# Pair sums and their low parts moved from Vector to GpSimd, with filter preparation and the group normalisations rescheduled inside the job loop

A Trainium2 kernel in raw Bass, reviewed for correctness before it was run.

## The reference

~~~python
import numpy as np
import jax
import jax.numpy as jnp
def _softmax(x, axis=-1):
    return jax.nn.softmax(x, axis=axis)
def _gelu(x):
    return jax.nn.gelu(x, approximate=True)
def _silu(x):
    return jax.nn.silu(x)
def _sigmoid(x):
    return jax.nn.sigmoid(x)
def _layernorm(x, axis=-1, eps=1e-05):
    m = jnp.mean(x, axis=axis, keepdims=True)
    v = jnp.var(x, axis=axis, keepdims=True)
    return (x - m) / jnp.sqrt(v + eps)
def _scatter_add(tgt, idx, src, axis=0):
    return tgt.at[idx].add(src)
def _segment_sum(src, seg, n):
    return jax.ops.segment_sum(src, seg, n)
kernel_name = 'mk_conv_preact_d2_conv_nchw384_r2_940166'
def setup_inputs(seed: int=0):
    np.random.seed(seed)
    _w = jnp.asarray
    def _rec_inputs():
        import jax
        import jax.numpy as jnp
        _gk = jax.random.key(seed)
        x = -0.0001476 + 0.9999 * jax.random.normal(jax.random.fold_in(_gk, 1), (32, 192, 56, 56), jnp.float32)
        return x
    x = _rec_inputs()
    def _L0_conv_setup():
        import jax, jax.numpy as jnp
        import numpy as np
        DIM = 192
        KERNEL = 31
        PAD = KERNEL // 2
        key = jax.random.key(seed)
        k1, k2 = jax.random.split(key)
        x = jax.random.normal(k1, (32, DIM, 56, 56), dtype=jnp.float32)
        weight = jax.random.normal(k2, (DIM, 1, KERNEL, KERNEL), dtype=jnp.float32)
        bias_term = jnp.zeros((DIM,), dtype=jnp.float32)
        return {'x': x, 'weight': weight, 'bias_term': bias_term}
    _L0_conv_all = _L0_conv_setup()
    _L0_conv_in = {k: v for k, v in _L0_conv_all.items() if k in ('weight', 'bias_term')}
    del _L0_conv_all
    def _L1_conv_setup():
        import jax, jax.numpy as jnp
        import numpy as np
        from jax import lax
        PLANES = 192
        N_POINTS = 4
        KERNEL_SIZE = 11
        INIT_RADIUS = 2.0 * (2.0 / KERNEL_SIZE)
        def _make_kernels(weight_coord, radius, weights):
            K = KERNEL_SIZE
            lin = jnp.linspace(-1.0, 1.0, K)
            gy, gx = jnp.meshgrid(lin, lin, indexing='ij')
            kernel_coord = jnp.stack([gy, gx], axis=0).reshape(2, K * K)
            diff = weight_coord[:, :, None, :] - kernel_coord.T[None, None, :, :]
            diff = jnp.transpose(diff, (0, 1, 3, 2)).reshape(1, N_POINTS, 2, K, K)
            d = jax.nn.relu(1.0 - jnp.abs(diff).sum(axis=2) / radius)
            kernels = jnp.matmul(weights, d.reshape(1, N_POINTS, K * K)).reshape(PLANES, K, K)
            kernels = jnp.flip(jnp.transpose(kernels, (0, 2, 1)), axis=1)
            return kernels
        key = jax.random.key(seed)
        k1, k2, k3 = jax.random.split(key, 3)
        x = jax.random.normal(k1, (16, PLANES, 32, 32), dtype=jnp.float32)
        weight_coord = jnp.clip(0.2 * jax.random.normal(k2, (1, N_POINTS, 2), dtype=jnp.float32), -1.0, 1.0)
        radius = jnp.full((1, N_POINTS, 1, 1), INIT_RADIUS, dtype=jnp.float32)
        weights = 0.02 * jax.random.normal(k3, (1, PLANES, N_POINTS), dtype=jnp.float32)
        return {'x': x, 'weight_coord': weight_coord, 'radius': radius, 'weights': weights}
    _L1_conv_all = _L1_conv_setup()
    _L1_conv_in = {k: v for k, v in _L1_conv_all.items() if k in ('weight_coord', 'radius', 'weights')}
    del _L1_conv_all
    return {'x': x, 'L0_conv_weight': _L0_conv_in['weight'], 'L0_conv_bias_term': _L0_conv_in['bias_term'], 'L1_conv_weight_coord': _L1_conv_in['weight_coord'], 'L1_conv_radius': _L1_conv_in['radius'], 'L1_conv_weights': _L1_conv_in['weights']}
def reference(x, L0_conv_weight, L0_conv_bias_term, L1_conv_weight_coord, L1_conv_radius, L1_conv_weights):
    import jax
    import jax.numpy as jnp
    def _L0_conv_ref(x, weight, bias_term):
        import jax, jax.numpy as jnp
        import numpy as np
        DIM = 192
        KERNEL = 31
        PAD = KERNEL // 2
        out = jax.lax.conv_general_dilated(x, weight, window_strides=(1, 1), padding=[(PAD, PAD), (PAD, PAD)], dimension_numbers=('NCHW', 'OIHW', 'NCHW'), feature_group_count=DIM)
        return out + bias_term[None, :, None, None]
    def _L1_conv_ref(x, weight_coord, radius, weights):
        import jax, jax.numpy as jnp
        import numpy as np
        from jax import lax
        PLANES = 192
        N_POINTS = 4
        KERNEL_SIZE = 11
        INIT_RADIUS = 2.0 * (2.0 / KERNEL_SIZE)
        def _make_kernels(weight_coord, radius, weights):
            K = KERNEL_SIZE
            lin = jnp.linspace(-1.0, 1.0, K)
            gy, gx = jnp.meshgrid(lin, lin, indexing='ij')
            kernel_coord = jnp.stack([gy, gx], axis=0).reshape(2, K * K)
            diff = weight_coord[:, :, None, :] - kernel_coord.T[None, None, :, :]
            diff = jnp.transpose(diff, (0, 1, 3, 2)).reshape(1, N_POINTS, 2, K, K)
            d = jax.nn.relu(1.0 - jnp.abs(diff).sum(axis=2) / radius)
            kernels = jnp.matmul(weights, d.reshape(1, N_POINTS, K * K)).reshape(PLANES, K, K)
            kernels = jnp.flip(jnp.transpose(kernels, (0, 2, 1)), axis=1)
            return kernels
        kernels = _make_kernels(weight_coord, radius, weights)
        pad = KERNEL_SIZE // 2
        out = lax.conv_general_dilated(x, kernels[:, None, :, :], window_strides=(1, 1), padding=[(pad, pad), (pad, pad)], dimension_numbers=('NCHW', 'OIHW', 'NCHW'), feature_group_count=PLANES)
        return out
    def _gn(v, G=32, eps=1e-05):
        B_, C_, H_, W_ = v.shape
        g = v.reshape(B_, G, C_ // G, H_, W_)
        m = jnp.mean(g, axis=(2, 3, 4), keepdims=True)
        s = jnp.var(g, axis=(2, 3, 4), keepdims=True)
        return ((g - m) / jnp.sqrt(s + eps)).reshape(v.shape)
    def _ln_c(v, eps=1e-06):
        m = jnp.mean(v, axis=1, keepdims=True)
        s = jnp.var(v, axis=1, keepdims=True)
        return (v - m) / jnp.sqrt(s + eps)
    def _ln_t(v, eps=1e-05):
        m = jnp.mean(v, axis=-1, keepdims=True)
        s = jnp.var(v, axis=-1, keepdims=True)
        return (v - m) / jnp.sqrt(s + eps)
    def _to_tokens(v):
        B_, C_, H_, W_ = v.shape
        return v.reshape(B_, C_, H_ * W_).transpose(0, 2, 1)
    def _from_tokens(t, like):
        B_, C_, H_, W_ = like.shape
        return t.transpose(0, 2, 1).reshape(B_, C_, H_, W_)
    x = x + _L0_conv_ref(_gn(x), L0_conv_weight, L0_conv_bias_term)
    x = x + _L1_conv_ref(_gn(x), L1_conv_weight_coord, L1_conv_radius, L1_conv_weights)
    return x
_drawn_inputs = setup_inputs
def setup_inputs(seed=0):
    import zlib
    import numpy as np
    out = dict(_drawn_inputs(seed))
    spreads = {'L0_conv_bias_term': (0.0, 2.0), 'L1_conv_radius': (0.3636363744735718, 0.6)}
    factors = {'L1_conv_weight_coord': 43.915, 'L1_conv_weights': 30.854}
    for name, (base, spread) in spreads.items():
        noise = np.random.default_rng([zlib.crc32(name.encode()), seed]).standard_normal(out[name].shape)
        drawn = base * np.exp(spread * noise) if base else spread * noise
        out[name] = jnp.asarray(drawn.astype(out[name].dtype))
    for name, factor in factors.items():
        out[name] = (out[name] * factor).astype(out[name].dtype)
    return out
~~~

## The kernel before

This version passed the check below.

~~~python
from contextlib import ExitStack
import concourse.bass as bass
from concourse import mybir
ALU = mybir.AluOpType
ACT = mybir.ActivationFunctionType
AX_X = mybir.AxisListType.X
F32 = mybir.dt.float32
F32R = mybir.dt.float32r
P = 128
B, C, H, W = 32, 192, 56, 56
GROUPS = 32
CG = C // GROUPS
BANDS = 4
HB = 16
HB_LAST = H - (BANDS - 1) * HB
RUN = HB * W
HALF = RUN // 2
HALVES = H * W // HALF
M = 2 * H
JW = W // 2
N = JW * B
BANK = 512
JH = JW // 2
N_OP = (2 * JH + JH + 1) * B
CP = 96
CT = C // CP
K1, K2 = 31, 11
POINTS = 4
EPS = 1e-5
X_RING = 4
H_RING = 3
P_RING = 2
T_RING = 2
AHEAD = 2
SLOTS = 2 * CG
NORM_STEPS = 24
class Filter:
    def __init__(self, K):
        self.K = K
        self.pad = K // 2
        self.top = (self.pad + 1) // 2
        self.D = 2 * self.top + 1
        near = range(-self.top - 1, self.top + 1)
        self.evens = [m for m in near if abs(2 * m) <= self.top]
        self.odds = [m for m in near if abs(2 * m + 1) <= self.top]
        self.sums = [m for m in near if m in self.evens or m in self.odds]
        self.base = 2 * self.sums[0]
        self.width = 2 * len(self.sums)
        self.L = self.D + len(self.sums)
        self.half = 2 * self.L
        self.row = 2 * self.half
        self.block = H * self.row
        self.windows = []
        for q in range(BANDS):
            first, last = HB * q, min(H, HB * q + HB) - 1
            self.windows.append((max(0, first - self.pad), min(H - 1, last + self.pad) + 1))
        self.margin = HB - 1
        self.rows = K + 2 * self.margin
        self.padded = self.rows * self.row
        self.pitch = (self.rows - self.margin) * self.row
    def taps(self, parity_in, parity_out):
        column = (parity_in - parity_out + self.pad) % 2
        shift = (column - parity_in + parity_out - self.pad) // 2
        return column, shift - self.base, len(range(column, self.K, 2))
    def products(self):
        return [
            (0, 0, JH, JH + 1, [(m, 2 * m + self.top) for m in self.evens]),
            (JH, 0, JH, JH, [(m, 2 * m + 1 + self.top) for m in self.odds]),
            (2 * JH, -1, JH + 1, JH, [(m, self.D + m - self.sums[0]) for m in self.sums]),
        ]
def job(i, s):
    if isinstance(i, int) and i == 0:
        return s
    if isinstance(i, int) and i == GROUPS:
        return SLOTS * i - SLOTS + s
    return i * SLOTS + (s - CG)
def slots(i):
    if isinstance(i, int) and i == 0:
        return range(CG)
    if isinstance(i, int) and i == GROUPS:
        return range(CG, SLOTS)
    return range(SLOTS)
def ring(i, s, size):
    return job(i if isinstance(i, int) else 1, s) % size
def later(i, s, k):
    s += k
    if isinstance(i, int) and i == 0:
        return (i, s) if s < CG else (1, s - CG)
    if s < SLOTS:
        return i, s
    if isinstance(i, int) and i == GROUPS:
        return None
    if isinstance(i, int) and i == GROUPS - 1:
        return GROUPS, s - SLOTS + CG
    return i + 1, s - SLOTS
def positive(value):
    return not isinstance(value, int) or value > 0
def conv_norm_kernel(nc, x, weight1, bias, coord, radius, weight2, out):
    f1, f2 = Filter(K1), Filter(K2)
    with ExitStack() as ctx:
        def sb(name, shape, dt=F32):
            return ctx.enter_context(nc.sbuf_tensor(name, shape, dt))
        def sem(name):
            return ctx.enter_context(nc.semaphore(name))
        raw = sb("raw", [P, X_RING, CG * RUN])
        scratch = sb("scratch", [P, RUN])
        xt = sb("xt", [P, B + N + B])
        xs = sb("xs", [P, (JH + 1) * B])
        x_hi = sb("x_hi", [P, H_RING, N_OP], F32R)
        x_lo = sb("x_lo", [P, H_RING, N_OP], F32R)
        p0 = sb("p0", [P, (JH + 1) * B])
        p1 = sb("p1", [P, JH * B])
        yt = sb("yt", [P, N])
        toep1 = sb("toep1", [P, T_RING, f1.block], F32R)
        toep2 = sb("toep2", [P, T_RING, f2.block], F32R)
        bias_all = sb("bias_all", [P, C])
        part1 = sb("part1", [P, 2, CG, 6])
        part2 = sb("part2", [P, 2, CG, 6])
        norm1 = sb("norm1", [P, 2])
        norm2 = sb("norm2", [P, 2])
        agg = sb("agg", [P, 2, 2])
        halves = sb("halves", [B, 2, HALVES])
        halves_tmp = sb("halves_tmp", [B, 2, HALVES])
        small = sb("small", [B, 8])
        w2_src = sb("w2_src", [CP, CT, POINTS])
        coord_all = sb("coord_all", [CP, POINTS * 2])
        radius_all = sb("radius_all", [CP, POINTS])
        lin = sb("lin", [CP, 2, K2])
        dist = sb("dist", [CP, 2, K2])
        dist_raw = sb("dist_raw", [CP, 2, K2])
        hat = sb("hat", [CP, K2 * K2])
        taps2 = sb("taps2", [CP, CT, K2 * K2])
        acc = ctx.enter_context(nc.psum_tensor("acc", [P, P_RING, 3, BANK], F32))
        padded1 = nc.dram_tensor("padded1", [C, 2, f1.padded], F32)
        padded2 = nc.dram_tensor("padded2", [C, 2, f2.padded], F32)
        x_landed = sem("x_landed")
        w_landed = sem("w_landed")
        params_landed = sem("params_landed")
        toep1_landed = [sem(f"toep1_landed{k}") for k in range(T_RING)]
        toep2_landed = [sem(f"toep2_landed{k}") for k in range(T_RING)]
        bufs_zeroed = sem("bufs_zeroed")
        toep_zeroed = sem("toep_zeroed")
        taps_chain = sem("taps_chain")
        taps_laid = sem("taps_laid")
        w_hi_ready = sem("w_hi_ready")
        w_lo_ready = sem("w_lo_ready")
        padded_stored = sem("padded_stored")
        parts1_ready = sem("parts1_ready")
        parts2_ready = sem("parts2_ready")
        norm_chain = sem("norm_chain")
        var_ready = sem("var_ready")
        std_ready = sem("std_ready")
        xn_ready = sem("xn_ready")
        xt_ready = sem("xt_ready")
        xs_ready = sem("xs_ready")
        hi_ready = sem("hi_ready")
        lo_ready = sem("lo_ready")
        conv_done = sem("conv_done")
        p01_done = sem("p01_done")
        p01_copied = sem("p01_copied")
        even_ready = sem("even_ready")
        odd_rest_ready = sem("odd_rest_ready")
        odd_ready = sem("odd_ready")
        y_ready = sem("y_ready")
        residual_added = sem("residual_added")
        out_stored = sem("out_stored")
        x_dram = x.rearrange("b (g c) h w -> b g c (h w)", c=CG)
        out_dram = out.rearrange("b (g c) h w -> b g c (h w)", c=CG)
        spare = raw[0:CP, 1:X_RING, :].rearrange("p g n -> p (g n)")
        area_size = f1.pitch + f1.padded
        area = spare[:, 0:area_size]
        w1_src = spare[:, area_size:area_size + CT * K1 * K1].rearrange("p (t n) -> p t n", t=CT)
        work_start = area_size + CT * K1 * K1
        work_size = K1 * 2 * f1.width
        def work(f, e):
            start = work_start + e * work_size
            return spare[:, start:start + f.K * 2 * f.width].rearrange("p (k o d) -> p k o d", o=2, d=f.width)
        def work_sums(f):
            start = work_start + 2 * work_size
            return spare[:, start:start + f.K * f.width].rearrange("p (k o d) -> p k o d", o=2, d=f.width // 2)
        def padded(f, place):
            return area[:, place * f.pitch:place * f.pitch + f.padded]
        def padded_rows(f, place, part):
            rows = padded(f, place).rearrange("p (r o e m) -> p r o e m", o=2, e=2, m=f.L)
            return rows[:, f.margin:f.margin + f.K, :, part, :]
        STAGES = [[(f1, 0, 0)], [(f1, 1, 0)], [(f2, 0, 0), (f2, 1, 2)]]
        LAID = [2 * sum(len(x) for x in STAGES[:k + 1]) for k in range(len(STAGES))]
        def x0_x1(tile):
            return tile.rearrange("p (j s b) -> p s j b", s=2, b=B)
        def apart(tile):
            return tile[:, 0:N].rearrange("p (s j b) -> p s j b", s=2, b=B)
        def raw_channel(g, c):
            return raw[:, g % X_RING, c * RUN:(c + 1) * RUN]
        def band_rows(q):
            return HB if q < BANDS - 1 else HB_LAST
        def raw_band(g, q, c0, c1):
            return raw[B * q:B * q + B, g % X_RING, c0 * RUN:c1 * RUN].rearrange(
                "p (c n) -> p c n", n=RUN)[:, :, 0:band_rows(q) * W]
        def dram_band(images, g, q, c0, c1):
            return images[:, g, c0:c1, q * RUN:q * RUN + band_rows(q) * W]
        def blocks(tile):
            return tile.rearrange("p (h j e) -> p j h e", h=HB, e=2)
        block = ctx.enter_context(nc.Block())
        @block.sync
        def _(sp):
            def load_x(g):
                for q in range(BANDS):
                    sp.dma_start(raw_band(g, q, 0, CG), dram_band(x_dram, g, q, 0, CG)).then_inc(x_landed, 16)
            def load_toeplitz(m, place, f, padded, toep, landed):
                for q in range(BANDS):
                    (lo, hi), rows = f.windows[q], band_rows(q)
                    first = HB - rows
                    src = bass.AP(padded, m * (2 * f.padded) + (lo - HB * q + f.pad + first) * f.row,
                                  [[f.row, rows], [f.padded, 2], [1, (hi - lo) * f.row]])
                    sp.dma_start(toep[2 * (HB * q + first):2 * HB * (q + 1), place, lo * f.row:hi * f.row].bitcast(F32), src
                                 ).then_inc(landed[place], 16)
            def load_toeplitz1(m, place):
                load_toeplitz(m, place, f1, padded1, toep1, toep1_landed)
            def load_toeplitz2(m, place):
                load_toeplitz(m, place, f2, padded2, toep2, toep2_landed)
            def store(g, c0, c1):
                for q in range(BANDS):
                    sp.dma_start(dram_band(out_dram, g, q, c0, c1), raw_band(g, q, c0, c1)).then_inc(out_stored, 16)
            sp.dma_start(w1_src, weight1.rearrange("(t p) o h w -> p t (o h w)", p=CP)).then_inc(w_landed, 16)
            load_x(0)
            sp.dma_start(w2_src[:], weight2.rearrange("o (t p) n -> p t (o n)", p=CP)).then_inc(params_landed, 16)
            sp.dma_start(coord_all[:], coord.rearrange("o n e -> o (n e)").to_broadcast([CP, POINTS * 2])).then_inc(params_landed, 16)
            sp.dma_start(radius_all[:], radius.rearrange("o n a b -> o (n a b)").to_broadcast([CP, POINTS])).then_inc(params_landed, 16)
            sp.dma_start(bias_all[:], bias.rearrange("(o c) -> o c", o=1).to_broadcast([P, C])).then_inc(params_landed, 16)
            for k, stage in enumerate(STAGES):
                sp.wait_ge(w_lo_ready, 2 * LAID[k])
                for f, t, place in stage:
                    target = padded1 if f is f1 else padded2
                    for e in range(2):
                        sp.dma_start(target[t * CP:(t + 1) * CP, e, :], padded(f, place + e)).then_inc(padded_stored, 16)
                sp.wait_ge(padded_stored, 16 * LAID[k])
                if k == 0:
                    sp.wait_ge(toep_zeroed, 2)
                    for m in range(T_RING):
                        load_toeplitz1(m, m)
            sp.wait_ge(x_landed, 16 * BANDS)
            load_x(1)
            for m in range(T_RING):
                load_toeplitz2(m, m)
            def iteration(i):
                for s in slots(i):
                    n = job(i, s)
                    if positive(n):
                        sp.wait_ge(conv_done, n)
                    if 1 <= s <= CG and not (isinstance(i, int) and (i == GROUPS or i * CG + s + 1 >= C)):
                        load_toeplitz1(i * CG + (s + 1), (s + 1) % T_RING)
                    if s == 0 and isinstance(i, int) and i == 1:
                        load_toeplitz1(CG + 1, 1)
                    if s == 0 and not (isinstance(i, int) and i < 2):
                        load_toeplitz2(i * CG - (CG - 1), 1)
                    if s > CG and not (isinstance(i, int) and (i - 1) * CG + s - CG + 1 >= C):
                        load_toeplitz2(i * CG + (s - 2 * CG + 1), (s - CG + 1) % T_RING)
                    if s == 1 and not (isinstance(i, int) and i < 2):
                        sp.wait_ge(residual_added, job(i, 0))
                        store(i - 2, CG // 2, CG)
                    if s == 2 and not (isinstance(i, int) and i + 2 >= GROUPS):
                        if positive(i - 1):
                            sp.wait_ge(out_stored, (i - 1) * (16 * BANDS * 2))
                        sp.wait_ge(x_landed, (i + 2) * (16 * BANDS))
                        load_x(i + 2)
                    if s == SLOTS - 2:
                        sp.wait_ge(residual_added, job(i, s - 2) + 1)
                        store(i - 1, 0, CG // 2)
            iteration(0)
            iteration(1)
            with sp.Fori(2, GROUPS - 2) as i:
                iteration(i)
            iteration(GROUPS - 2)
            iteration(GROUPS - 1)
            sp.wait_ge(conv_done, job(GROUPS, CG))
            sp.wait_ge(residual_added, job(GROUPS, CG))
            store(GROUPS - 2, CG // 2, CG)
            load_toeplitz2(C - CG + 1, 1)
            iteration(GROUPS)
            sp.wait_ge(residual_added, SLOTS * GROUPS)
            store(GROUPS - 1, CG // 2, CG)
            sp.wait_ge(out_stored, 16 * BANDS * 2 * GROUPS)
        @block.gpsimd
        def _(pool):
            nc.gpsimd.memset(toep1[:].bitcast(F32), 0.0).then_inc(toep_zeroed, 1)
            nc.gpsimd.memset(toep2[:].bitcast(F32), 0.0).then_inc(toep_zeroed, 1)
            def combine(i, s):
                n = job(i, s)
                pool.wait_ge(p01_copied, n * 2 + 2)
                if positive(n):
                    pool.wait_ge(y_ready, n)
                nc.gpsimd.tensor_tensor(x0_x1(yt[:])[:, 0], p0[:, 0:JH * B].rearrange("p (j b) -> p j b", b=B),
                                        p1[:].rearrange("p (j b) -> p j b", b=B), ALU.add).then_inc(even_ready, 1)
                pool.wait_ge(even_ready, n + 1)
                nc.gpsimd.tensor_tensor(p1[:], p0[:, B:(JH + 1) * B], p1[:], ALU.add).then_inc(odd_rest_ready, 1)
            def iteration(i):
                for s in slots(i):
                    combine(i, s)
            iteration(0)
            with pool.Fori(1, GROUPS - 1) as i:
                iteration(i)
            iteration(GROUPS - 1)
            iteration(GROUPS)
        @block.scalar
        def _(act):
            def high_part(i, s):
                n = job(i, s)
                act.wait_ge(xs_ready, n + 1)
                if positive(n - (H_RING - 1)):
                    act.wait_ge(conv_done, n - (H_RING - 1))
                h = ring(i, s, H_RING)
                nc.scalar.activation(apart(x_hi[:, h, :]), x0_x1(xt[:, B:B + N]), ACT.Copy).then_inc(hi_ready, 1)
                nc.scalar.activation(x_hi[:, h, N:N_OP], xs[:], ACT.Copy).then_inc(hi_ready, 1)
            def copy_products(i, s):
                n = job(i, s)
                act.wait_ge(p01_done, n + 1)
                if positive(n):
                    act.wait_ge(odd_ready, n)
                acc_n = acc[:, ring(i, s, P_RING)]
                nc.scalar.activation(p0[:], acc_n[:, 0, 0:(JH + 1) * B], ACT.Copy).then_inc(p01_copied, 1)
                nc.scalar.activation(p1[:], acc_n[:, 1, 0:JH * B], ACT.Copy).then_inc(p01_copied, 1)
            def root(f):
                act.wait_ge(var_ready, f + 1)
                nc.scalar.activation(small[:, 5:6], small[:, 4:5], ACT.Sqrt).then_inc(std_ready, 1)
            def filters_high(k):
                done = LAID[k] - 2 * len(STAGES[k])
                if k > 0:
                    act.wait_ge(padded_stored, 16 * done)
                for f, t, place in STAGES[k]:
                    for e in range(2):
                        done += 1
                        act.wait_ge(taps_laid, done)
                        dst = padded_rows(f, place + e, 0).bitcast(F32R)
                        first = -f.top - f.base
                        nc.scalar.activation(dst[:, :, :, 0:f.D], work(f, e)[:, :, :, first:first + f.D], ACT.Copy
                                             ).then_inc(w_hi_ready, 1)
                        nc.scalar.activation(dst[:, :, :, f.D:f.L], work_sums(f), ACT.Copy).then_inc(w_hi_ready, 1)
            filters_high(0)
            root(0)
            for s in range(AHEAD):
                high_part(0, s)
            filters_high(1)
            filters_high(2)
            def iteration(i):
                for s in slots(i):
                    after = later(i, s, AHEAD)
                    if after:
                        high_part(*after)
                    copy_products(i, s)
                    if isinstance(i, int) and i == 0:
                        if s == CG - 1 - AHEAD:
                            root(1)
                        if s == CG - 1:
                            root(2)
                    elif s == SLOTS - 1 - AHEAD and not (isinstance(i, int) and i == GROUPS):
                        root(i * 2 + 1)
                        if not (isinstance(i, int) and i == GROUPS - 1):
                            root(i * 2 + 2)
            iteration(0)
            with act.Fori(1, GROUPS - 1) as i:
                iteration(i)
            iteration(GROUPS - 1)
            iteration(GROUPS)
        @block.vector
        def _(dve):
            def normalisation(f, g, parts, parts_ready, norm):
                done = [0]
                def link(ins):
                    done[0] += 1
                    ins.then_inc(norm_chain, 1)
                def settle():
                    dve.wait_ge(norm_chain, f * NORM_STEPS + done[0])
                dve.wait_ge(parts_ready, (g + 1) * (2 * CG))
                nc.vector.memset(small[:, 1:2], 0.0)
                link(nc.vector.bn_aggr(agg[:, 0, :], parts[:, 0].rearrange("p c k -> p (c k)")))
                link(nc.vector.bn_aggr(agg[0:B * (BANDS - 1), 1, :],
                                       parts[0:B * (BANDS - 1), 1].rearrange("p c k -> p (c k)")))
                settle()
                for k in range(HALVES):
                    q = k // 2
                    link(nc.vector.tensor_copy(halves[:, :, k], agg[B * q:B * q + B, k % 2, :]))
                settle()
                link(nc.vector.tensor_reduce(small[:, 0:1], halves[:, 0, :], AX_X, ALU.add))
                settle()
                link(nc.vector.tensor_scalar(small[:, 6:7], small[:, 0:1], 1.0 / HALVES, None, ALU.mult))
                settle()
                link(nc.vector.tensor_scalar(halves_tmp[:, 0, :], halves[:, 0, :], small[:, 6:7], None, ALU.subtract))
                settle()
                link(nc.vector.tensor_tensor(halves_tmp[:, 1, :], halves_tmp[:, 0, :], halves_tmp[:, 0, :], ALU.mult))
                settle()
                link(nc.vector.tensor_tensor(halves_tmp[:, 0, :], halves_tmp[:, 1, :], halves[:, 1, :], ALU.add))
                settle()
                link(nc.vector.tensor_reduce(small[:, 3:4], halves_tmp[:, 0, :], AX_X, ALU.add))
                settle()
                nc.vector.tensor_scalar(small[:, 4:5], small[:, 3:4], 1.0 / HALVES, EPS, ALU.mult, ALU.add).then_inc(var_ready, 1)
                dve.wait_ge(std_ready, f + 1)
                link(nc.vector.reciprocal(small[:, 7:8], small[:, 5:6]))
                settle()
                link(nc.vector.tensor_tensor(small[:, 0:1], small[:, 7:8], small[:, 7:8], ALU.mult))
                settle()
                link(nc.vector.tensor_tensor(small[:, 3:4], small[:, 0:1], small[:, 4:5], ALU.mult))
                settle()
                link(nc.vector.tensor_scalar(small[:, 0:1], small[:, 3:4], -0.5, 1.5, ALU.mult, ALU.add))
                settle()
                link(nc.vector.tensor_tensor(small[:, 7:8], small[:, 7:8], small[:, 0:1], ALU.mult))
                settle()
                for q in range(BANDS):
                    link(nc.vector.tensor_copy(norm[B * q:B * q + B, :], small[:, 6:8]))
                settle()
                assert done[0] == NORM_STEPS
            def statistics(parts, parts_ready, g, c):
                for k in range(2):
                    held = P if k == 0 else B * (BANDS - 1)
                    nc.vector.bn_stats(parts[0:held, k, c, :], raw_channel(g, c)[0:held, k * HALF:(k + 1) * HALF]
                                       ).then_inc(parts_ready, 1)
            def prepare(i, s):
                n = job(i, s)
                g, c = (i, s) if s < CG else (i - 1, s - CG)
                norm = norm1 if s < CG else norm2
                if positive(n):
                    dve.wait_ge(xt_ready, n)
                if positive(n - AHEAD):
                    dve.wait_ge(residual_added, n - AHEAD)
                nc.vector.tensor_scalar(scratch[:], raw_channel(g, c), norm[:, 0:1], norm[:, 1:2],
                                        ALU.subtract, ALU.mult).then_inc(xn_ready, 1)
                dve.wait_ge(xn_ready, n + 1)
                if positive(n):
                    dve.wait_ge(lo_ready, n * 2)
                nc.vector.transpose(xt[:, B:B + N].rearrange("p (j b) -> p j b", b=B),
                                    blocks(scratch[:])[:, :, ::-1, :]).then_inc(xt_ready, 1)
                dve.wait_ge(xt_ready, n + 1)
                pairs = xt[:].rearrange("p (j s b) -> p s j b", s=2, b=B)
                nc.vector.tensor_tensor(xs[:].rearrange("p (j b) -> p j b", b=B), pairs[:, 0], pairs[:, 1], ALU.add
                                        ).then_inc(xs_ready, 1)
            def low_part(i, s):
                n = job(i, s)
                h = ring(i, s, H_RING)
                dve.wait_ge(hi_ready, n * 2 + 2)
                nc.vector.tensor_tensor(apart(x_lo[:, h, :]), x0_x1(xt[:, B:B + N]),
                                        apart(x_hi[:, h, :].bitcast(F32)), ALU.subtract).then_inc(lo_ready, 1)
                nc.vector.tensor_tensor(x_lo[:, h, N:N_OP], xs[:], x_hi[:, h, N:N_OP].bitcast(F32), ALU.subtract
                                        ).then_inc(lo_ready, 1)
            def finish(i, s, prepared):
                n = job(i, s)
                g, c = (i, s) if s < CG else (i - 1, s - CG)
                dve.wait_ge(conv_done, n + 1)
                dve.wait_ge(odd_rest_ready, n + 1)
                nc.vector.tensor_tensor(x0_x1(yt[:])[:, 1],
                                        acc[:, ring(i, s, P_RING), 2, 0:JH * B].rearrange("p (j b) -> p j b", b=B),
                                        p1[:].rearrange("p (j b) -> p j b", b=B), ALU.subtract).then_inc(odd_ready, 1)
                dve.wait_ge(odd_ready, n + 1)
                dve.wait_ge(xt_ready, prepared)
                if positive(n):
                    dve.wait_ge(residual_added, n)
                nc.vector.transpose(blocks(scratch[:]), yt[:].rearrange("p (j b) -> p j b", b=B)).then_inc(y_ready, 1)
                dve.wait_ge(y_ready, n + 1)
                if s < CG:
                    nc.vector.scalar_tensor_tensor(raw_channel(g, c), scratch[:], bias_all[:, bass.ds(g * CG + c, 1)],
                                                   raw_channel(g, c), ALU.add, ALU.add).then_inc(residual_added, 1)
                else:
                    nc.vector.tensor_tensor(raw_channel(g, c), scratch[:], raw_channel(g, c), ALU.add
                                            ).then_inc(residual_added, 1)
            nc.vector.memset(area, 0.0).then_inc(bufs_zeroed, 1)
            nc.vector.memset(spare[:, work_start:work_start + 2 * work_size], 0.0).then_inc(bufs_zeroed, 1)
            nc.vector.memset(xt[:, 0:B], 0.0).then_inc(bufs_zeroed, 1)
            nc.vector.memset(xt[:, B + N:], 0.0).then_inc(bufs_zeroed, 1)
            nc.vector.memset(raw[B * (BANDS - 1):P].rearrange("p g (c n) -> p (g c) n", n=RUN)[:, :, HALF:RUN], 0.0
                             ).then_inc(bufs_zeroed, 1)
            nc.vector.memset(acc[B * (BANDS - 1):P], 0.0).then_inc(bufs_zeroed, 1)
            dve.wait_ge(bufs_zeroed, 6)
            steps = [0]
            def step(ins):
                steps[0] += 1
                ins.then_inc(taps_chain, 1)
                dve.wait_ge(taps_chain, steps[0])
            def taps_11x11():
                for k in range(K2):
                    at = -1.0 + 2.0 * k / (K2 - 1)
                    nc.vector.memset(lin[:, 0, k:k + 1], at)
                    step(nc.vector.memset(lin[:, 1, K2 - 1 - k:K2 - k], at))
                dve.wait_ge(params_landed, 16 * 4)
                step(nc.vector.reciprocal(radius_all[:], radius_all[:]))
                for p in range(POINTS):
                    for axis in range(2):
                        step(nc.vector.tensor_scalar(dist_raw[:, axis, :], lin[:, axis, :],
                                                     coord_all[:, 2 * p + axis:2 * p + axis + 1], None, ALU.subtract))
                    step(nc.vector.scalar_tensor_tensor(dist[:], dist_raw[:], -1.0, dist_raw[:], ALU.mult, ALU.max))
                    grid = hat[:].rearrange("p (h w) -> p h w", w=K2)
                    step(nc.vector.tensor_tensor(grid, dist[:, 0, :].unsqueeze(1).to_broadcast([CP, K2, K2]),
                                                 dist[:, 1, :].unsqueeze(2).to_broadcast([CP, K2, K2]), ALU.add))
                    step(nc.vector.tensor_scalar(hat[:], hat[:], radius_all[:, p:p + 1], -1.0, ALU.mult, ALU.mult))
                    step(nc.vector.tensor_scalar(hat[:], hat[:], 1.0, 0.0, ALU.add, ALU.max))
                    for t in range(CT):
                        if p == 0:
                            step(nc.vector.tensor_scalar(taps2[:, t, :], hat[:], w2_src[:, t, p:p + 1], None, ALU.mult))
                        else:
                            step(nc.vector.scalar_tensor_tensor(taps2[:, t, :], hat[:], w2_src[:, t, p:p + 1], taps2[:, t, :],
                                                                ALU.mult, ALU.add))
            def filters_low(k):
                done = LAID[k] - 2 * len(STAGES[k])
                if k > 0:
                    dve.wait_ge(padded_stored, 16 * done)
                if k == 2:
                    step(nc.vector.memset(area[:, 0:3 * f2.pitch + f2.padded], 0.0))
                    step(nc.vector.memset(spare[:, work_start:work_start + 2 * work_size], 0.0))
                for f, t, place in STAGES[k]:
                    taps = (w1_src if f is f1 else taps2)[:, t, :].rearrange("p (h w) -> p h w", w=f.K)
                    for e in range(2):
                        done += 1
                        for o in range(2):
                            column, first, count = f.taps(e, o)
                            step(nc.vector.tensor_copy(work(f, e)[:, :, o, first:first + count],
                                                       taps[:, ::-1, column:column + 2 * count - 1:2]))
                        pairs = work(f, e).rearrange("p k o (m s) -> p k o s m", s=2)
                        for o in range(2):
                            step(nc.vector.tensor_tensor(work_sums(f)[:, :, o, :], pairs[:, :, o, 0, :],
                                                         pairs[:, :, o, 1, :], ALU.add))
                        nc.vector.memset(small[:, 2:3], 0.0).then_inc(taps_laid, 1)
                        dve.wait_ge(w_hi_ready, 2 * done)
                        low, high = padded_rows(f, place + e, 1).bitcast(F32R), padded_rows(f, place + e, 0)
                        first = -f.top - f.base
                        nc.vector.tensor_tensor(low[:, :, :, 0:f.D], work(f, e)[:, :, :, first:first + f.D],
                                                high[:, :, :, 0:f.D], ALU.subtract).then_inc(w_lo_ready, 1)
                        nc.vector.tensor_tensor(low[:, :, :, f.D:f.L], work_sums(f), high[:, :, :, f.D:f.L], ALU.subtract
                                                ).then_inc(w_lo_ready, 1)
                        dve.wait_ge(w_lo_ready, 2 * done)
            dve.wait_ge(w_landed, 16)
            filters_low(0)
            dve.wait_ge(x_landed, 16 * BANDS)
            for c in range(CG):
                statistics(part1, parts1_ready, 0, c)
            normalisation(0, 0, part1, parts1_ready, norm1)
            for s in range(AHEAD):
                prepare(0, s)
                low_part(0, s)
            taps_11x11()
            filters_low(1)
            filters_low(2)
            def iteration(i):
                peeled = isinstance(i, int)
                for s in slots(i):
                    after = later(i, s, AHEAD)
                    if s == 0 and not (peeled and (i == 0 or i >= GROUPS - 1)):
                        dve.wait_ge(x_landed, (i + 2) * (16 * BANDS))
                    if after:
                        prepare(*after)
                    if peeled and i == 0:
                        if s == CG - 1 - AHEAD:
                            dve.wait_ge(x_landed, 16 * BANDS * 2)
                            for c in range(CG):
                                statistics(part1, parts1_ready, 1, c)
                            normalisation(1, 1, part1, parts1_ready, norm1)
                    elif not (peeled and i >= GROUPS - 1):
                        if s < CG:
                            statistics(part1, parts1_ready, i + 1, s)
                    if s == SLOTS - 1 - AHEAD and not (peeled and i == GROUPS):
                        normalisation(i * 2 + 1, i, part2, parts2_ready, norm2)
                        if not (peeled and i == GROUPS - 1):
                            normalisation(i * 2 + 2, i + 1, part1, parts1_ready, norm1)
                    n = job(i, s)
                    finish(i, s, min(n + 1 + AHEAD, SLOTS * GROUPS) if isinstance(n, int) else n + (1 + AHEAD))
                    if s < CG:
                        dve.wait_ge(residual_added, job(i, s) + 1)
                    if after:
                        low_part(*after)
                    if s < CG:
                        statistics(part2, parts2_ready, i, s)
                    if peeled and i == 0 and s == CG - 1:
                        normalisation(2, 0, part2, parts2_ready, norm2)
            iteration(0)
            with dve.Fori(1, GROUPS - 1) as i:
                iteration(i)
            iteration(GROUPS - 1)
            iteration(GROUPS)
        @block.tensor
        def _(pe):
            def toeplitz(toep, f, place, part, k):
                return bass.AP(toep, place * f.block + part * f.L + k, [[T_RING * f.block, P], [f.half, M]])
            def convolve(i, s, f, toep, place):
                h, p = ring(i, s, H_RING), ring(i, s, P_RING)
                for bank, (start, j_in, n_in, n_out, matrices) in enumerate(f.products()):
                    matrices = sorted(matrices, key=lambda x: abs(x[0]))
                    for m, k in matrices:
                        j0, j1 = max(0, j_in - m), min(n_out, j_in + n_in - m)
                        dst = acc[0:M, p, bank, j0 * B:j1 * B]
                        cols = slice((start + j0 + m - j_in) * B, (start + j1 + m - j_in) * B)
                        for part, src in ((0, x_hi), (0, x_lo), (1, x_hi)):
                            last = nc.tensor.matmul(dst, toeplitz(toep, f, place, part, k), src[:, h, cols],
                                                    start=(m == 0 and part == 0 and src is x_hi),
                                                    stop=(m == matrices[-1][0] and part == 1), skip_group_check=True)
                    if bank == 1:
                        last.then_inc(p01_done, 1)
                return last
            def iteration(i):
                for s in slots(i):
                    n = job(i, s)
                    pe.wait_ge(lo_ready, n * 2 + 2)
                    if positive(n + 1 - P_RING):
                        pe.wait_ge(odd_ready, n + 1 - P_RING)
                    if s < CG:
                        pe.wait_ge(toep1_landed[s % T_RING], i * (16 * BANDS * CG // T_RING) + 16 * BANDS * (s // T_RING + 1))
                        last = convolve(i, s, f1, toep1, s % T_RING)
                    else:
                        c = s - CG
                        pe.wait_ge(toep2_landed[c % T_RING],
                                   (i - 1) * (16 * BANDS * CG // T_RING) + 16 * BANDS * (c // T_RING + 1))
                        last = convolve(i, s, f2, toep2, c % T_RING)
                    last.then_inc(conv_done, 1)
            iteration(0)
            with pe.Fori(1, GROUPS - 1) as i:
                iteration(i)
            iteration(GROUPS - 1)
            iteration(GROUPS)
_INS = ["x", "L0_conv_weight", "L0_conv_bias_term", "L1_conv_weight_coord", "L1_conv_radius", "L1_conv_weights"]
def kernel(**inputs):
    import numpy as _np
    import concourse.bacc as _bacc
    from concourse.bass_utils import run_bass_kernel_spmd as _run
    nc = _bacc.Bacc("TRN2", target_bir_lowering=False, num_devices=1)
    arrays, args = {}, []
    for name in _INS:
        a = _np.ascontiguousarray(inputs[name])
        arrays[f"in_{name}_dram"] = a
        args.append(nc.dram_tensor(f"in_{name}_dram", a.shape, mybir.dt.from_np(a.dtype), kind="ExternalInput").ap())
    out = nc.dram_tensor("out_0_dram", (B, C, H, W), F32, kind="ExternalOutput").ap()
    conv_norm_kernel(nc, *args, out)
    r = _run(nc, [arrays], core_ids=[0])
    return r.results[0]["out_0_dram"]
~~~

## The change

The change takes load off the Vector engine. The pair sums `xs` and their low part are now formed on GpSimd, and the tensor engine starts the first two products of a channel before the sums are ready, waiting on the new `lo_sums_ready` only before the third.

Filter stages 1 and 2 move out of the start-up path into the first two jobs, so convolution begins once the first half of the 31x31 filters is stored. The normalisations at slots 0 and 5 now run several jobs before their results are needed, and ScalarE drains products before it splits the next input.

~~~diff
--- before.py
+++ after.py
@@ -154,8 +154,9 @@
         xt_ready = sem("xt_ready")
         xs_ready = sem("xs_ready")
         hi_ready = sem("hi_ready")
         lo_ready = sem("lo_ready")
+        lo_sums_ready = sem("lo_sums_ready")
         conv_done = sem("conv_done")
         p01_done = sem("p01_done")
         p01_copied = sem("p01_copied")
         even_ready = sem("even_ready")
@@ -226,30 +227,34 @@
             sp.dma_start(w2_src[:], weight2.rearrange("o (t p) n -> p t (o n)", p=CP)).then_inc(params_landed, 16)
             sp.dma_start(coord_all[:], coord.rearrange("o n e -> o (n e)").to_broadcast([CP, POINTS * 2])).then_inc(params_landed, 16)
             sp.dma_start(radius_all[:], radius.rearrange("o n a b -> o (n a b)").to_broadcast([CP, POINTS])).then_inc(params_landed, 16)
             sp.dma_start(bias_all[:], bias.rearrange("(o c) -> o c", o=1).to_broadcast([P, C])).then_inc(params_landed, 16)
-            for k, stage in enumerate(STAGES):
+            def store_filters(k):
                 sp.wait_ge(w_lo_ready, 2 * LAID[k])
-                for f, t, place in stage:
+                for f, t, place in STAGES[k]:
                     target = padded1 if f is f1 else padded2
                     for e in range(2):
                         sp.dma_start(target[t * CP:(t + 1) * CP, e, :], padded(f, place + e)).then_inc(padded_stored, 16)
                 sp.wait_ge(padded_stored, 16 * LAID[k])
-                if k == 0:
-                    sp.wait_ge(toep_zeroed, 2)
-                    for m in range(T_RING):
-                        load_toeplitz1(m, m)
-            sp.wait_ge(x_landed, 16 * BANDS)
-            load_x(1)
+            store_filters(0)
+            sp.wait_ge(toep_zeroed, 2)
             for m in range(T_RING):
-                load_toeplitz2(m, m)
+                load_toeplitz1(m, m)
             def iteration(i):
                 for s in slots(i):
                     n = job(i, s)
                     if positive(n):
                         sp.wait_ge(conv_done, n)
                     if 1 <= s <= CG and not (isinstance(i, int) and (i == GROUPS or i * CG + s + 1 >= C)):
                         load_toeplitz1(i * CG + (s + 1), (s + 1) % T_RING)
+                    if isinstance(i, int) and i == 0 and s in (1, 2):
+                        store_filters(s)
+                        if s == 2:
+                            sp.wait_ge(x_landed, 16 * BANDS)
+                            load_x(1)
+                            for m in range(T_RING):
+                                load_toeplitz2(m, m)
+                            continue
                     if s == 0 and isinstance(i, int) and i == 1:
                         load_toeplitz1(CG + 1, 1)
                     if s == 0 and not (isinstance(i, int) and i < 2):
                         load_toeplitz2(i * CG - (CG - 1), 1)
@@ -257,9 +262,9 @@
                         load_toeplitz2(i * CG + (s - 2 * CG + 1), (s - CG + 1) % T_RING)
                     if s == 1 and not (isinstance(i, int) and i < 2):
                         sp.wait_ge(residual_added, job(i, 0))
                         store(i - 2, CG // 2, CG)
-                    if s == 2 and not (isinstance(i, int) and i + 2 >= GROUPS):
+                    if s == (4 if isinstance(i, int) and i == 0 else 2) and not (isinstance(i, int) and i + 2 >= GROUPS):
                         if positive(i - 1):
                             sp.wait_ge(out_stored, (i - 1) * (16 * BANDS * 2))
                         sp.wait_ge(x_landed, (i + 2) * (16 * BANDS))
                         load_x(i + 2)
@@ -292,11 +297,33 @@
                 nc.gpsimd.tensor_tensor(x0_x1(yt[:])[:, 0], p0[:, 0:JH * B].rearrange("p (j b) -> p j b", b=B),
                                         p1[:].rearrange("p (j b) -> p j b", b=B), ALU.add).then_inc(even_ready, 1)
                 pool.wait_ge(even_ready, n + 1)
                 nc.gpsimd.tensor_tensor(p1[:], p0[:, B:(JH + 1) * B], p1[:], ALU.add).then_inc(odd_rest_ready, 1)
+            def add_pairs(i, s):
+                n = job(i, s)
+                pool.wait_ge(xt_ready, n + 1)
+                if positive(n):
+                    pool.wait_ge(lo_sums_ready, n)
+                pairs = xt[:].rearrange("p (j s b) -> p s j b", s=2, b=B)
+                nc.gpsimd.tensor_tensor(xs[:].rearrange("p (j b) -> p j b", b=B), pairs[:, 0], pairs[:, 1], ALU.add
+                                        ).then_inc(xs_ready, 1)
+            def low_sums(i, s):
+                n = job(i, s)
+                h = ring(i, s, H_RING)
+                pool.wait_ge(hi_ready, n * 2 + 2)
+                nc.gpsimd.tensor_tensor(x_lo[:, h, N:N_OP], xs[:], x_hi[:, h, N:N_OP].bitcast(F32), ALU.subtract
+                                        ).then_inc(lo_sums_ready, 1)
+            for s in range(AHEAD):
+                add_pairs(0, s)
+                low_sums(0, s)
             def iteration(i):
                 for s in slots(i):
+                    after = later(i, s, AHEAD)
+                    if after:
+                        add_pairs(*after)
                     combine(i, s)
+                    if after:
+                        low_sums(*after)
             iteration(0)
             with pool.Fori(1, GROUPS - 1) as i:
                 iteration(i)
             iteration(GROUPS - 1)
@@ -304,13 +331,14 @@
         @block.scalar
         def _(act):
             def high_part(i, s):
                 n = job(i, s)
-                act.wait_ge(xs_ready, n + 1)
+                act.wait_ge(xt_ready, n + 1)
                 if positive(n - (H_RING - 1)):
                     act.wait_ge(conv_done, n - (H_RING - 1))
                 h = ring(i, s, H_RING)
                 nc.scalar.activation(apart(x_hi[:, h, :]), x0_x1(xt[:, B:B + N]), ACT.Copy).then_inc(hi_ready, 1)
+                act.wait_ge(xs_ready, n + 1)
                 nc.scalar.activation(x_hi[:, h, N:N_OP], xs[:], ACT.Copy).then_inc(hi_ready, 1)
             def copy_products(i, s):
                 n = job(i, s)
                 act.wait_ge(p01_done, n + 1)
@@ -338,25 +366,25 @@
             filters_high(0)
             root(0)
             for s in range(AHEAD):
                 high_part(0, s)
-            filters_high(1)
-            filters_high(2)
             def iteration(i):
+                peeled = isinstance(i, int)
                 for s in slots(i):
+                    if s == 0 and not (peeled and i == 0):
+                        root(i * 2)
+                    if s == CG - 1 and not (peeled and (i == 0 or i == GROUPS - 1)):
+                        root(i * 2 + 1)
+                    copy_products(i, s)
                     after = later(i, s, AHEAD)
                     if after:
                         high_part(*after)
-                    copy_products(i, s)
-                    if isinstance(i, int) and i == 0:
-                        if s == CG - 1 - AHEAD:
-                            root(1)
-                        if s == CG - 1:
-                            root(2)
-                    elif s == SLOTS - 1 - AHEAD and not (isinstance(i, int) and i == GROUPS):
-                        root(i * 2 + 1)
-                        if not (isinstance(i, int) and i == GROUPS - 1):
-                            root(i * 2 + 2)
+                    if peeled and i == 0 and s == CG - 1 - AHEAD:
+                        root(1)
+                    if peeled and i == GROUPS - 1 and s == SLOTS - 1 - AHEAD:
+                        root(2 * GROUPS - 1)
+                    if peeled and i == 0 and s in (0, 1):
+                        filters_high(s + 1)
             iteration(0)
             with act.Fori(1, GROUPS - 1) as i:
                 iteration(i)
             iteration(GROUPS - 1)
@@ -424,23 +452,18 @@
                 nc.vector.tensor_scalar(scratch[:], raw_channel(g, c), norm[:, 0:1], norm[:, 1:2],
                                         ALU.subtract, ALU.mult).then_inc(xn_ready, 1)
                 dve.wait_ge(xn_ready, n + 1)
                 if positive(n):
-                    dve.wait_ge(lo_ready, n * 2)
+                    dve.wait_ge(lo_ready, n)
+                    dve.wait_ge(xs_ready, n)
                 nc.vector.transpose(xt[:, B:B + N].rearrange("p (j b) -> p j b", b=B),
                                     blocks(scratch[:])[:, :, ::-1, :]).then_inc(xt_ready, 1)
-                dve.wait_ge(xt_ready, n + 1)
-                pairs = xt[:].rearrange("p (j s b) -> p s j b", s=2, b=B)
-                nc.vector.tensor_tensor(xs[:].rearrange("p (j b) -> p j b", b=B), pairs[:, 0], pairs[:, 1], ALU.add
-                                        ).then_inc(xs_ready, 1)
             def low_part(i, s):
                 n = job(i, s)
                 h = ring(i, s, H_RING)
-                dve.wait_ge(hi_ready, n * 2 + 2)
+                dve.wait_ge(hi_ready, n * 2 + 1)
                 nc.vector.tensor_tensor(apart(x_lo[:, h, :]), x0_x1(xt[:, B:B + N]),
                                         apart(x_hi[:, h, :].bitcast(F32)), ALU.subtract).then_inc(lo_ready, 1)
-                nc.vector.tensor_tensor(x_lo[:, h, N:N_OP], xs[:], x_hi[:, h, N:N_OP].bitcast(F32), ALU.subtract
-                                        ).then_inc(lo_ready, 1)
             def finish(i, s, prepared):
                 n = job(i, s)
                 g, c = (i, s) if s < CG else (i - 1, s - CG)
                 dve.wait_ge(conv_done, n + 1)
@@ -533,18 +556,18 @@
             for s in range(AHEAD):
                 prepare(0, s)
                 low_part(0, s)
             taps_11x11()
-            filters_low(1)
-            filters_low(2)
             def iteration(i):
                 peeled = isinstance(i, int)
                 for s in slots(i):
                     after = later(i, s, AHEAD)
                     if s == 0 and not (peeled and (i == 0 or i >= GROUPS - 1)):
                         dve.wait_ge(x_landed, (i + 2) * (16 * BANDS))
                     if after:
                         prepare(*after)
+                    if s == 0 and not (peeled and i == 0):
+                        normalisation(i * 2, i - 1, part2, parts2_ready, norm2)
                     if peeled and i == 0:
                         if s == CG - 1 - AHEAD:
                             dve.wait_ge(x_landed, 16 * BANDS * 2)
                             for c in range(CG):
@@ -552,22 +575,22 @@
                             normalisation(1, 1, part1, parts1_ready, norm1)
                     elif not (peeled and i >= GROUPS - 1):
                         if s < CG:
                             statistics(part1, parts1_ready, i + 1, s)
-                    if s == SLOTS - 1 - AHEAD and not (peeled and i == GROUPS):
-                        normalisation(i * 2 + 1, i, part2, parts2_ready, norm2)
-                        if not (peeled and i == GROUPS - 1):
-                            normalisation(i * 2 + 2, i + 1, part1, parts1_ready, norm1)
+                        if s == CG - 1:
+                            normalisation(i * 2 + 1, i + 1, part1, parts1_ready, norm1)
+                    if peeled and i == GROUPS - 1 and s == SLOTS - 1 - AHEAD:
+                        normalisation(2 * GROUPS - 1, i, part2, parts2_ready, norm2)
                     n = job(i, s)
                     finish(i, s, min(n + 1 + AHEAD, SLOTS * GROUPS) if isinstance(n, int) else n + (1 + AHEAD))
                     if s < CG:
                         dve.wait_ge(residual_added, job(i, s) + 1)
                     if after:
                         low_part(*after)
                     if s < CG:
                         statistics(part2, parts2_ready, i, s)
-                    if peeled and i == 0 and s == CG - 1:
-                        normalisation(2, 0, part2, parts2_ready, norm2)
+                    if peeled and i == 0 and s in (0, 1):
+                        filters_low(s + 1)
             iteration(0)
             with dve.Fori(1, GROUPS - 1) as i:
                 iteration(i)
             iteration(GROUPS - 1)
@@ -578,8 +601,10 @@
                 return bass.AP(toep, place * f.block + part * f.L + k, [[T_RING * f.block, P], [f.half, M]])
             def convolve(i, s, f, toep, place):
                 h, p = ring(i, s, H_RING), ring(i, s, P_RING)
                 for bank, (start, j_in, n_in, n_out, matrices) in enumerate(f.products()):
+                    if bank == 2:
+                        pe.wait_ge(lo_sums_ready, job(i, s) + 1)
                     matrices = sorted(matrices, key=lambda x: abs(x[0]))
                     for m, k in matrices:
                         j0, j1 = max(0, j_in - m), min(n_out, j_in + n_in - m)
                         dst = acc[0:M, p, bank, j0 * B:j1 * B]
@@ -593,9 +618,9 @@
                 return last
             def iteration(i):
                 for s in slots(i):
                     n = job(i, s)
-                    pe.wait_ge(lo_ready, n * 2 + 2)
+                    pe.wait_ge(lo_ready, n + 1)
                     if positive(n + 1 - P_RING):
                         pe.wait_ge(odd_ready, n + 1 - P_RING)
                     if s < CG:
                         pe.wait_ge(toep1_landed[s % T_RING], i * (16 * BANDS * CG // T_RING) + 16 * BANDS * (s // T_RING + 1))
~~~

## The check

The check is the build for the chip, then a run in the instruction-level simulator with its race detector on. The run must end, and the outputs must be finite and agree with the reference within bounds. The ways it can end:

A. it passes
B. a data race: two accesses to the same memory (SBUF, PSUM or DRAM) that nothing orders, a PSUM bank conflict among them
C. a semaphore race: a wait that different increments can meet, or an increment or clear that is not ordered with a wait and can change what the wait sees
D. deadlock or hang: instructions wait on each other for ever, whether the build finds the cycle, the simulator stops, or the run times out
E. NaN or inf turns up in an output or on the way
F. wrong values: finite, but they differ from the reference by more than the check allows
G. a read of memory that was never written or still holds another tile's data, or an access out of bounds
H. the build refuses the kernel: no space, an operand or instruction that the hardware rules do not allow, or a check of the builder such as low-precision accumulation
I. the chip stops the program with an error

## The review, before the run

Take job k as the current slot; work for job k+2 is prepared in that slot.

**xt.** Vector writes it in `prepare`. Its readers are ScalarE's first copy, GpSimd's `add_pairs` and Vector's `low_part`. The next write waits for `lo_ready >= n` and `xs_ready >= n`. `low_part` of job n-1 itself waited for `hi_ready >= 2(n-1)+1`, so all three readers are covered. The zero edges of `xt` are written before the first `xt_ready`. The removed `xt_ready` wait in `prepare` is replaced by the path through `hi_ready`.

**xs.** GpSimd writes it; ScalarE's second copy and `low_sums` read it. `low_sums` waits for `hi_ready >= 2n+2`, which follows ScalarE's `xs_ready` wait. This also orders GpSimd's own read after its write across its cores. The overwrite waits for `lo_sums_ready >= n`.

**x_hi and x_lo, ring of 3.** ScalarE waits for `conv_done >= n-2`, so job n-3 is finished. Vector and GpSimd inherit that through `hi_ready`. Products 0 and 1 read columns 0 to 896, and product 2 reads 896 to 1376. PE's `lo_ready >= n+1` therefore suffices for the first two, and `lo_sums_ready >= job+1` covers both sum halves for the third. ScalarE and GpSimd may write the upper columns while PE reads the lower ones; the ranges are disjoint.

**Counts.** `lo_ready`, `xs_ready` and `lo_sums_ready` rise once per job, and `hi_ready` twice, in order on one engine. Waiting for 2n+1 picks out the first copy of job n.

**Normalisation order.** Vector runs f=0, f=1 in iteration 0, then 2i at slot 0 and 2i+1 at slot 5 for i=1..30, then 62 and 63 in iteration 31. ScalarE's `root` calls have the same sequence, so `var_ready` and `std_ready` stay aligned; Vector's own order keeps `norm_chain` aligned at 24 per call.
- `norm2` is rewritten at slot 0. Its last old reader is `prepare` of slot 11, issued at slot 9 of the previous iteration; its first new reader is issued at slot 4.
- `norm1` is rewritten at slot 5, after its last use at slot 3 and before slot 10.
- `part2` is aggregated before `statistics` overwrites it at the end of slot 0.
- In iteration 31, slot 9 prepares slot 11 before f=63 replaces `norm2`.

**Deadlock.** At slots 0 and 5, ScalarE blocks in `root` before `copy_products(k)`. Vector reaches the variance before `finish(k)`, and needs only slot k-1 work from ScalarE and GpSimd. For f=1 and f=63, `root` follows `high_part(k+2)`, and Vector's `prepare(k+2)` precedes the normalisation. No cycle closes.

**Filters in iteration 0.** `filters_low(1)` and `filters_high(1)` both follow their slot 0. SP has stored stage 0 (`padded_stored` 32) and loads Toeplitz channel 2 before `store_filters(1)` waits for `w_lo_ready` 8. Channel 3 is loaded before `store_filters(2)`. PE is never held by a filter that SP cannot load.

**raw aliasing.** `spare` overlays raw slots 1 to 3 on partitions 0 to 95. `load_x(1)` comes after `padded_stored` 128, so filter work is over; jobs 0 to 2 touch only raw slot 0. `load_x(2)` moves to slot 4 behind `x_landed` 128. Vector wants 128 at slot 3 and 192 at iteration 1; both are supplied. The `continue` skips nothing that applies to slot 2 of iteration 0.

**PSUM and shapes.** Bank ownership is unchanged. The new GpSimd operations touch only SBUF, and all widths are 480. The arithmetic is the same fp32 add and subtract.

**Least trusted.** `low_sums` writes a float32r tile from GpSimd, where Vector wrote it before. No line shown proves that the build accepts that producer, though nothing shown forbids it. Next is the reliance on transitive ordering for GpSimd's write of `x_lo`, which closes through ScalarE.

Chances: A 86%, B 4%, C 1%, D 3%, E 0.5%, F 1.5%, G 0.5%, H 3%, I 0.5%.
Forecast: A.

## The result

The version passed the check.

## Which parts matter

Each of these was run through the same check:

- the change without its part at lines 252 to 299 (from `if s == 0 and isinstance(i, int) and i == 1:`) of the kernel before: deadlocked ("DeadlockException: Deadlock detected! / simulate(): machine quiescent with 61 timeline(s) still parked — deadlock: /   core 0 I-1041: parked on SemWait { wait: SyncWait { sync_type: semaphore, id: 121, ant_name: Some("xs_ready"), wait_mode: sem_ge_imm, wait_value: Some(1), wait_reg: None }, receive_overhead_ns: 8 }")
- the change without its part at lines 349 to 442 (from `copy_products(i, s)`) of the kernel before: failed with a data race ("RaceCondition: Single-core race (core 0) / WRITE(xs) without proper synchronization with prior op WRITE(xs) which is DVE instruction #61, but this WRITE is only synchronized with DVE instructions through #60. / Prior Instruction I-1885 : DVE TensorTensor wait:S[xt_ready]>=1 out=[dt.float32@xs_set:[[480, 128], [1, 480]]] in=[dt.float32@xt_set:[[960, 128], [64, 15], [1, 32]], dt.float32@xt_set+32:[[960, 128], [64, 15], [1, 32]]] op=AluOpType.add  update:S[xs_ready]++1")

## Why

The change hands `xs` and its low part from one engine to another, so each must have exactly one writer and every waiter must count that writer. Two runs with a part left out test this.

**Nobody writes `xs`.** The first run leaves out lines 252 to 299, which include GpSimd's `add_pairs` and `low_sums` and also SP's filter stores inside iteration 0. The only increment of `xs_ready` then disappears, because Vector's add is already gone.
- ScalarE passes `act.wait_ge(xt_ready, n + 1)` for job 0, makes its first copy, then stops at `act.wait_ge(xs_ready, n + 1)`, value 1.
- Vector passes `prepare(0, 0)` and `low_part(0, 0)`, then stops in `prepare(0, 1)` at `dve.wait_ge(xs_ready, n)`, also value 1.

The printed wait, `xs_ready` at 1, fits both; the report does not say which engine it is.

**Two engines write `xs`.** The second run leaves out lines 349 to 442, so Vector's old add stays beside GpSimd's; the range also covers other lines of ScalarE and of Vector's `low_part`. The report shows Vector's add behind `wait:S[xt_ready]>=1`, which is job 0. GpSimd's first `add_pairs` waits for the same value, which covers the transpose but not the add after it. The message says so: synchronised "only" through #60, while the add is #61. In the full version GpSimd is the only writer.

**Reuse of `xs`.** GpSimd rewrites it after `pool.wait_ge(lo_sums_ready, n)`. `low_sums` of the job before had waited for `hi_ready` at `n * 2 + 2`, so ScalarE's second copy has read `xs` too. Waiting for `n * 2 + 1` there would leave `xs` and the upper `x_hi` columns open (not run).

**Reuse of `xt`.** ScalarE, GpSimd and Vector read it. `dve.wait_ge(lo_ready, n)` covers Vector and, through `low_part`, ScalarE's first copy. `dve.wait_ge(xs_ready, n)` covers GpSimd. Without the second wait the transpose could overwrite `xt` under the add, for jobs 1 and 2 at least (not run).

**Early start of the tensor engine.** `products()` puts banks 0 and 1 on columns 0 to 896 and bank 2 on 896 to 1376. `pe.wait_ge(lo_ready, n + 1)` covers the first range. `pe.wait_ge(lo_sums_ready, job(i, s) + 1)` stands before bank 2. Placing it after bank 2's matmuls would race on `x_lo` (not run).

**Order of slots.** On GpSimd `add_pairs` for job k+2 precedes `combine` for job k. Vector's `prepare(k+2)` precedes `finish(k)`, and ScalarE's `copy_products(k)` now precedes `high_part(k+2)`. With these orders the waits among the three engines close no cycle. If GpSimd ran `combine(k)` first while ScalarE kept its old order, ScalarE would wait for `xs_ready` and GpSimd for `p01_copied`, each from later work (not run).

**Normalisations.** Vector's `normalisation` and ScalarE's `root` follow f = 0, 1, then 2i at slot 0 and 2i+1 at slot 5 for i = 1 to 30, then 62 and 63. `settle` uses `f * NORM_STEPS`, so a swapped pair would break the counts (not run).

**Filters in the first two jobs.** SP reaches `store_filters(1)` after `conv_done` 1 and `store_filters(2)` after `conv_done` 2. Vector reaches each `filters_low` after the `finish` that waited for the same value. `load_x(1)`, which overwrites the scratch in `raw`, follows `padded_stored` at 128.

The evidence does not test the last six places one by one. Each partial run stopped at its first fault, so it says nothing about what lay behind it. The full pass shows that the build accepts GpSimd writing the float32r tile `x_lo`.

## On a chip

The pass shows correct order and values in the simulator, not that the move is faster. By the Trainium skill's page on SBUF, GpSimd instructions that read SBUF contend with Vector instructions that take two SBUF inputs, and its GPSIMD page measures a two-input add at about twice Vector's time. No run on a chip is shown.

## The review in hindsight

The forecast of A was right. The deciding step was to list all three readers of `xt` and close them with two waits: "The next write waits for `lo_ready >= n` and `xs_ready >= n`", with ScalarE covered through `low_part`. The same treatment of `xs`, and the column split 0 to 896 against 896 to 1376, closed the early start of the tensor engine.

The two partial runs agree with its ownership claims: without GpSimd's part `xs_ready` is never raised, and with Vector's old add kept `xs` has two unordered writers.

The place of least trust, GpSimd writing a float32r tile, was marked as something no printed line proves; the pass settles it. The review did not set ScalarE's new order, products before the next input, against GpSimd's order, but its conclusion that no cycle closes stands.

## What to carry to other kernels

When an operation moves to another engine, check that the old writer is gone, that the new one raises the semaphore, and that every waiter counts the new increments. One half of such a move without the other gave a deadlock here, and the reverse half gave a write-write race. A wait on an earlier step of an engine, such as the transpose before an add, does not cover that engine's next instruction.
